# A change to a kernel

A Trainium2 kernel in Tile. Each change is traced through the code before it is run; then its result is given, and at the end why.

## The inputs

From the reference program:

~~~python
kernel_name = 'mk_gnn_preln_d1_gnn_r8_e49cb8'
_drawn_inputs = setup_inputs
def setup_inputs(seed: int=0):
    np.random.seed(seed)
    _w = jnp.asarray
    def _rec_inputs():
        import jax
        import jax.numpy as jnp
        _gk = jax.random.key(seed)
        x = -0.0003713 + 1 * jax.random.normal(jax.random.fold_in(_gk, 1), (6250, 256), jnp.float32)
        src = jax.random.randint(jax.random.fold_in(_gk, 2), (100000,), 0, 6250, jnp.int32)
        dst = jax.random.randint(jax.random.fold_in(_gk, 3), (100000,), 0, 6250, jnp.int32)
        _o = jnp.argsort(dst, stable=True)
        src = src[_o]
        dst = dst[_o]
        return (x, src, dst)
    x, src, dst = _rec_inputs()
    def _L0_gnn_setup():
        import jax, jax.numpy as jnp
        import numpy as np
        N = 6250
        E = 100000
        C = 256
        NOUT = 64
        NL = 4
        def _glorot(key, shape):
            fan_in, fan_out = (shape[-2], shape[-1])
            lim = np.sqrt(6.0 / (fan_in + fan_out)).astype(np.float32)
            return jax.random.uniform(key, shape, jnp.float32, -lim, lim)
        key = jax.random.key(seed)
        ks = jax.random.split(key, 16)
        inp = {'x': jax.random.normal(ks[0], (N, C), jnp.float32), 'src': jax.random.randint(ks[1], (E,), 0, N, jnp.int32), 'dst': jax.random.randint(ks[2], (E,), 0, N, jnp.int32), 'W1s': _glorot(ks[3], (NL - 1, C, C)), 'b1s': jax.random.normal(ks[4], (NL - 1, C), jnp.float32) * 0.01, 'W2s': _glorot(ks[5], (NL - 1, C, C)), 'b2s': jax.random.normal(ks[6], (NL - 1, C), jnp.float32) * 0.01, 'W3s': _glorot(ks[7], (NL - 1, C, C)), 'b3s': jax.random.normal(ks[8], (NL - 1, C), jnp.float32) * 0.01, 'cW1': _glorot(ks[9], (C, C)), 'cb1': jax.random.normal(ks[10], (C,), jnp.float32) * 0.01, 'cW2': _glorot(ks[11], (C, NOUT)), 'cb2': jax.random.normal(ks[12], (NOUT,), jnp.float32) * 0.01, 'cW3': _glorot(ks[13], (NOUT, C)), 'cb3': jax.random.normal(ks[14], (C,), jnp.float32) * 0.01}
        return inp
    _L0_gnn_all = _L0_gnn_setup()
    _L0_gnn_in = {k: v for k, v in _L0_gnn_all.items() if k in ('W1s', 'b1s', 'W2s', 'b2s', 'W3s', 'b3s', 'cW1', 'cb1', 'cW2', 'cb2', 'cW3', 'cb3')}
    del _L0_gnn_all
    return {'x': x, 'src': src, 'dst': dst, 'L0_gnn_W1s': _L0_gnn_in['W1s'], 'L0_gnn_b1s': _L0_gnn_in['b1s'], 'L0_gnn_W2s': _L0_gnn_in['W2s'], 'L0_gnn_b2s': _L0_gnn_in['b2s'], 'L0_gnn_W3s': _L0_gnn_in['W3s'], 'L0_gnn_b3s': _L0_gnn_in['b3s'], 'L0_gnn_cW1': _L0_gnn_in['cW1'], 'L0_gnn_cb1': _L0_gnn_in['cb1'], 'L0_gnn_cW2': _L0_gnn_in['cW2'], 'L0_gnn_cb2': _L0_gnn_in['cb2'], 'L0_gnn_cW3': _L0_gnn_in['cW3'], 'L0_gnn_cb3': _L0_gnn_in['cb3']}
def setup_inputs(seed=0):
    import zlib
    import numpy as np
    out = dict(_drawn_inputs(seed))
    spreads = {}
    factors = {'x': 36.531,
     'L0_gnn_b1s': 64.0,
     'L0_gnn_b2s': 39.015,
     'L0_gnn_b3s': 29.823,
     'L0_gnn_cb1': 200.0,
     'L0_gnn_cb2': 200.0,
     'L0_gnn_cb3': 200.0}
    for name, (base, spread) in spreads.items():
        noise = np.random.default_rng([zlib.crc32(name.encode()), seed]).standard_normal(out[name].shape)
        drawn = base * np.exp(spread * noise) if base else spread * noise
        out[name] = jnp.asarray(drawn.astype(out[name].dtype))
    for name, factor in factors.items():
        out[name] = (out[name] * factor).astype(out[name].dtype)
    return out
~~~

## The kernel

This version passes the check below. Parts that the changes do not touch are left out, as marked.

~~~python
from contextlib import ExitStack
import concourse.bass as bass
import concourse.tile as tile
from concourse import mybir
from concourse.masks import make_identity
from concourse._compat import with_exitstack
F32 = mybir.dt.float32
I32 = mybir.dt.int32
U8 = mybir.dt.uint8
F32R = mybir.dt.float32r
BF16 = mybir.dt.bfloat16
AF = mybir.ActivationFunctionType
OP = mybir.AluOpType
PSUM = bass.MemoryType.PSUM
DRAM = bass.MemoryType.DRAM
P = 128
@with_exitstack
def any_edges(
    ctx: ExitStack,
# ... lines 20 to 33 left out
    cW3: bass.AP,
    cb3: bass.AP,
    out: bass.AP,
):
    nc = tc.nc
    N, C = x.shape
    (E,) = src.shape
    NLAYER = W1s.shape[0]
    NOUT = cW2.shape[1]
    EPS = 1e-5
    KC = C // P
    NT = -(-N // P)
    LAST = N - (NT - 1) * P
# ... lines 47 to 51 left out
    AHEAD = 8
    GN = 4
    groups = [(t, min(GN, NT - t)) for t in range(0, NT, GN)]
    const = ctx.enter_context(tc.tile_pool(name="const", bufs=1))
    dram = ctx.enter_context(tc.tile_pool(name="dram", bufs=1, space=DRAM))
# ... lines 57 to 69 left out
    slots = dram.tile([P * NSLOT, 1], I32, name="slots")
    tables = [dram.tile([N + 1, C], F32, name=f"table{l}") for l in range(NLAYER + 1)]
    for tb in tables:
        nc.scalar.dma_start(out=tb[N:N + 1, :], in_=zrow)
    def rows_io(ap, t0, n, sb, load):
        whole = n if t0 + n < NT or LAST == P else n - 1
        if whole:
            d = ap[t0 * P:(t0 + whole) * P, :].rearrange("(t p) c -> p t c", p=P)
            s = sb[:, :whole, :]
            nc.sync.dma_start(out=s if load else d, in_=d if load else s)
        if whole < n:
            d = ap[(t0 + whole) * P:N, :]
            s = sb[:LAST, whole, :]
            nc.sync.dma_start(out=s if load else d, in_=d if load else s)
    def load_x(pool, t0, n):
        xt = pool.tile([P, GN, C], F32, name="xt", bufs=3)
        if t0 + n == NT and LAST < P:
            nc.vector.memset(xt[:, n - 1, :], 0.0)
        rows_io(x, t0, n, xt, True)
        return xt
    acc3 = acc.rearrange("p (t c) -> p t c", c=C)
    def norm_relu(pool):
        for t0, n in groups:
            xt = load_x(pool, t0, n)
            for i in range(n):
                stats = pool.tile([P, nc.vector.BN_STATS_DIM], F32, name="stats")
                nc.vector.bn_stats(stats, xt[:, i, :])
# ... lines 97 to 103 left out
                nc.vector.tensor_scalar(h, xt[:, i, :], mv[:, 0:1], rstd[:, 0:1],
                                        op0=OP.subtract, op1=OP.mult)
                nc.scalar.activation(acc3[:, t0 + i, :], h, AF.Relu)
            rows_io(tables[0], t0, n, acc3[:, t0:t0 + n, :], False)
    with tc.tile_pool(name="prep", bufs=1) as prep, tc.tile_pool(
        name="norm", bufs=2
    ) as norm, tc.tile_pool(
        name="prep_ps", bufs=2, space=PSUM
    ) as pps, tc.tile_pool(name="prep_ps1", bufs=1, space=PSUM) as pps1:
        fill = prep.tile([P, NSLOT], I32, name="fill")
        nc.vector.memset(fill, N * P)
# ... lines 115 to 121 left out
        nc.vector.memset(src_i, N)
# ... lines 123 to 146 left out
        before = prep.tile([P, P], F32, name="before")
        nc.vector.tensor_scalar(before, before_i, 0.0, None, op0=OP.is_gt)
# ... lines 149 to 153 left out
        for b in range(NB):
            nc.vector.tensor_scalar(eq[:, b, :], hi, float(b), None, op0=OP.is_equal,
                                    op1=OP.add, accum_out=cnt[:, b:b + 1])
# ... lines 157 to 159 left out
        nc.vector.tensor_scalar(tiles_i, tot, float(P - 1), None, op0=OP.add)
        nc.vector.tensor_scalar(tiles_i, tiles_i, 7, None, op0=OP.arith_shift_right)
        tiles = prep.tile([P, NB], F32, name="tiles")
        nc.vector.tensor_copy(tiles, tiles_i)
        ends = prep.tile([P, NB], F32, name="ends")
        nc.vector.tensor_tensor_scan(ends, ones_row[:, :NB], tiles, 0.0, op0=OP.mult, op1=OP.add)
        base = prep.tile([P, NB], F32, name="base")
        nc.vector.tensor_sub(base, ends, tiles)
        nc.vector.tensor_scalar(base, base, float(P), -1.0, op0=OP.mult, op1=OP.add)
        prior = pps1.tile([P, NB], F32, name="prior")
        nc.tensor.matmul(prior, before, cnt, start=True, stop=True)
# ... lines 171 to 174 left out
        nc.vector.tensor_scalar(tt_i[:NB], tot_t[:NB], float(P - 1), None, op0=OP.add)
# ... lines 176 to 184 left out
        for s in range(0, NSLOT, 512):
            w = min(512, NSLOT - s)
            row = pps1.tile([1, 512], F32, name="row")
            nc.tensor.matmul(row[:, :w], ones[:NT, :1], begun[:NT, s:s + w], start=True, stop=True)
            nc.vector.tensor_scalar(off[:, s:s + w], row[:, :w], -1.0, float(C),
                                    op0=OP.add, op1=OP.mult)
        rank = prep.tile([P, EC], F32, name="rank")
        nc.vector.memset(rank, 0.0)
        for b in range(NB):
            run = pps.tile([P, EC], F32, name="run")
            nc.vector.tensor_tensor_scan(run, ones_row, eq[:, b, :], base[:, b:b + 1],
                                         op0=OP.mult, op1=OP.add)
            nc.vector.copy_predicated(rank, eq[:, b, :], run)
        slot = prep.tile([P, EC], I32, name="slot")
# ... lines 199 to 201 left out
        nc.vector.tensor_scalar(slot, slot, 7, None, op0=OP.arith_shift_right)
        addr = prep.tile([P, EC], I32, name="addr")
        nc.vector.scalar_tensor_tensor(addr, lane, float(NSLOT), slot, op0=OP.mult, op1=OP.add)
        scatters = []
        for c in range(EC):
            st = nc.gpsimd.indirect_dma_start(
                out=slots[:, :],
                out_offset=bass.IndirectOffsetOnAxis(ap=addr[:, c:c + 1], axis=0),
# ... lines 210 to 212 left out
            tc.declare_no_dep(st.ins, group="scatter", reason="each edge has a slot of its own")
            tc.add_to_no_dep_group("scatter", st.ins)
            scatters.append(st.ins)
        norm_relu(norm)
        held = prep.tile([P, NSLOT], I32, name="held")
# ... lines 218 to 224 left out
        nc.vector.tensor_scalar(idx, held, 7, None, op0=OP.arith_shift_right)
# ... lines 226 to 228 left out
    wpool = ctx.enter_context(tc.tile_pool(name="weights", bufs=1))
# ... lines 230 to 247 left out
    for l in range(NLAYER):
        layers.append((
# ... lines 250 to 253 left out
    cw3 = wpool.tile([NOUT, C], F32, name="cw3")
    nc.scalar.dma_start(out=cw3, in_=cW3)
    head = (load_w("cw1", cW1), load_b("cb1", cb1), load_w("cw2", cW2), load_b("cb2", cb2),
            cw3, load_bcast("cb3", cb3))
    work = ctx.enter_context(tc.tile_pool(name="work", bufs=2))
    gath = ctx.enter_context(tc.tile_pool(name="gath", bufs=24))
    hots = ctx.enter_context(tc.tile_pool(name="hots", bufs=AHEAD + 4))
    ps_e = ctx.enter_context(tc.tile_pool(name="ps_e", bufs=3, space=PSUM))
    ps_m = ctx.enter_context(tc.tile_pool(name="ps_m", bufs=5, space=PSUM))
    def aggregate(table):
        rows, hot, at = {}, {}, {}
        def ready(j):
            rows[j] = gath.tile([P, C], F32, name="rows")
            nc.gpsimd.indirect_dma_start(
                out=rows[j], out_offset=None, in_=table[:, :],
                in_offset=bass.IndirectOffsetOnAxis(ap=idx[:, j:j + 1], axis=0),
            )
            hot[j] = hots.tile([P, P], F32, name="hot")
            nc.vector.tensor_scalar(hot[j], iota_lo, lo[:, j:j + 1], None, op0=OP.is_equal)
        with tc.manual_schedule(engines={mybir.EngineType.DVE}):
            for j in range(AHEAD):
                ready(j)
            for j in range(NTILE):
# ... lines 277 to 281 left out
                if j + AHEAD < NTILE:
                    ready(j + AHEAD)
                sums = ps_e.tile([P, C], F32, name="sums")
                nc.tensor.matmul(sums, hot.pop(j), rows.pop(j), start=True, stop=True)
                dest = acc[:, bass.ds(at[j % GR], C)]
                nc.vector.tensor_tensor(dest, dest, sums, OP.add)
    def dense(hin, k, w, b, m, width, name):
        mc = -(-m // P)
        mp = min(m, P)
        ht = work.tile([P, KC, GN * P], F32, name=name)
# ... lines 292 to 298 left out
    def mlp(weights, mid, table):
        w1, b1, w2, b2, w3, b3 = weights
        for t0, n in groups:
            width = n * P
            ht = work.tile([P, KC, GN * P], F32, name="ht")
# ... lines 304 to 311 left out
            if table is None:
                xt = load_x(work, t0, n)
                nc.gpsimd.tensor_tensor(xt[:, :n, :], xt[:, :n, :],
                                        b3[:, None, :].to_broadcast([P, n, C]), OP.add)
                o = work.tile([P, GN, C], F32, name="o")
            for i in range(0, n, 2):
                m = min(2, n - i)
                ps = ps_m.tile([P, 2, C], F32, name="ps")
                for q in range(m):
                    cols = slice((i + q) * P, (i + q + 1) * P)
                    if table is None:
                        nc.tensor.matmul(ps[:, q, :], h2[:mid, 0, cols], w3, start=True, stop=True)
                    else:
                        for c in range(KC):
                            nc.tensor.matmul(ps[:, q, :], h2[:, c, cols], w3[:, c, :],
                                             start=(c == 0), stop=(c == KC - 1))
                if table is None:
                    nc.vector.tensor_tensor(o[:, i:i + m, :], ps[:, :m, :], xt[:, i:i + m, :], OP.add)
                else:
                    nc.vector.tensor_tensor(acc3[:, t0 + i:t0 + i + m, :], ps[:, :m, :],
                                            b3[:, None, :].to_broadcast([P, m, C]), OP.add)
            if table is None:
                rows_io(out, t0, n, o, False)
            else:
                rows_io(table, t0, n, acc3[:, t0:t0 + n, :], False)
    for l in range(NLAYER):
        aggregate(tables[l])
        mlp(layers[l], C, tables[l + 1])
    aggregate(tables[NLAYER])
    mlp(head, NOUT, None)
@with_exitstack
def sorted_edges(
    ctx: ExitStack,
# ... lines 345 to 359 left out
    cW3: bass.AP,
    cb3: bass.AP,
    out: bass.AP,
):
    nc = tc.nc
    N, C = x.shape
    (E,) = src.shape
    NLAYER = W1s.shape[0]
    NOUT = cW2.shape[1]
    EPS = 1e-5
    KC = C // P
    NT = -(-N // P)
    LAST = N - (NT - 1) * P
# ... lines 373 to 376 left out
    W = 512
    AHEAD = 3
    BATCH = 4
    Q = P // 4
    TS = 9
    T = 2 * TS
    CUT = (3, 5)
    ROUNDS = [(3, 3), (4, 4), (0, 5), (1, 6), (2, 7), (None, 8)]
# ... lines 385 to 392 left out
    assert gone[-2] == panels[-1] and sorted(
        b + i for b, n in gone[:-2] + gone[-1:] + panels for i in range(n)) == list(range(NT))
    NQ = len(gone)
    PW = 4 * T
    left = [T * sum(n for _, n in gone[:q]) for q in range(NQ + 1)]
    const = ctx.enter_context(tc.tile_pool(name="const", bufs=1))
    dram = ctx.enter_context(tc.tile_pool(name="dram", bufs=1, space=DRAM))
    ps_g = ctx.enter_context(tc.tile_pool(name="ps_g", bufs=1, space=PSUM))
    ps_m = ctx.enter_context(tc.tile_pool(name="ps_m", bufs=2, space=PSUM))
    XY = const.tile([P, NT, 2 * C], F32R, name="XY")
    ident = const.tile([P, P], F32, name="ident")
    clT = const.tile([P, 2, GSUB, NSUB - S0], BF16, name="clT")
    cT, loT = clT[:, 0], clT[:, 1]
    idx = const.tile([P, left[NQ]], I32, name="idx")
    rel = const.tile([P, left[NQ]], F32, name="rel")
    colf = const.tile([P, P], F32, name="colf")
    cols = const.tile([P, HW], BF16, name="cols")
# ... lines 410 to 415 stand in the diff
        whole = n if t0 + n < NT or LAST == P else n - 1
        if whole:
            d = ap[t0 * P:(t0 + whole) * P, :].rearrange("(t p) c -> p t c", p=P)
            s = sb[:, :whole, :]
            nc.sync.dma_start(out=s if load else d, in_=d if load else s)
        if whole < n:
            for r0, r1 in ((0, LAST // 16 * 16), (LAST // 16 * 16, LAST)):
                d = ap[(t0 + whole) * P + r0:(t0 + whole) * P + r1, :]
                s = sb[r0:r1, whole, :]
                nc.sync.dma_start(out=s if load else d, in_=d if load else s)
    def load_w(name, ap, pool, queue, **kw):
        k = ap.shape[0] // P
        w = pool.tile([P, k, ap.shape[1]], F32, name=name, **kw)
        queue.dma_start(out=w, in_=ap.rearrange("(k p) n -> p k n", p=P))
        return w
    def load_biases(pool):
        R = 3 * NLAYER + 2
        rows = pool.tile([R, C], F32, name="brows", bufs=1)
        nc.gpsimd.memset(rows, 0.0)
        r = 0
        for ap in (b1s, cb1, b2s, b3s, cb2):
            n, c = ap.shape if len(ap.shape) == 2 else (1, ap.shape[0])
            nc.scalar.dma_start(out=rows[r:r + n, :c], in_=ap if len(ap.shape) == 2
# ... lines 439 to 441 left out
        def turn():
            ps = ps_m.tile([P, W], F32, name="ps")
            for k in range(KC):
                nc.tensor.transpose(ps[:, k * R:(k + 1) * R], rows[:, k * P:(k + 1) * P],
                                    ident[:R, :R])
            nc.scalar.copy(bias, ps[:, :KC * R].rearrange("p (k r) -> p k r", k=KC))
        n = NLAYER + 1
        return turn, ([bias[:, :, l] for l in range(n)],
                      [bias[:, :, n + l] for l in range(NLAYER)] + [bias[:, :, R - 1]],
                      [bias[:, :, n + NLAYER + l] for l in range(NLAYER)])
    def fused(pool, w3_aps, w1_aps):
        loaded = []
        def load(l):
            if l < NLAYER:
                loaded.append((load_w("w3", w3_aps[l], pool, nc.scalar, bufs=2),
# ... lines 457 to 459 left out
        yield
        for l in range(NLAYER):
            w3, w1 = loaded[l]
            w3t = pool.tile([P, KC, C], F32, name="w3t", bufs=1)
            for k in range(KC):
                ps = ps_m.tile([P, W], F32, name="ps")
                for i in range(KC):
                    nc.tensor.transpose(ps[:, i * P:(i + 1) * P], w3[:, i, k * P:(k + 1) * P],
                                        ident)
                nc.scalar.copy(w3t[:, k, :], ps[:, :C])
            b3b = pool.tile([P, KC, P], F32, name="b3b", bufs=1)
            nc.gpsimd.tensor_copy(b3b, b3[l][:, :, None].to_broadcast([P, KC, P]))
            yield
            w = pool.tile([P, KC + 1, C], F32, name="w31", bufs=1)
            for i in range(KC + 1):
                ps = ps_m.tile([P, W], F32, name="ps")
                for k in range(KC):
                    left = w3t[:, k, i * P:(i + 1) * P] if i < KC else b3b[:, k, :]
                    nc.tensor.matmul(ps[:, :C], left, w1[:, k, :], start=(k == 0),
                                     stop=(k == KC - 1))
                nc.scalar.copy(w[:, i, :], ps[:, :C])
            nc.sync.dma_start(out=w31d[l], in_=w.rearrange("p k c -> p (k c)"))
            load(l + 2)
            yield
    split_e = dram.tile([E + P, 2], F32, name="split_e")
    def look(pool):
# ... lines 486 to 502 left out
        yield
# ... lines 504 to 511 left out
        nc.gpsimd.tensor_scalar(edge, edge, 0.5, None, op0=OP.add)
# ... lines 513 to 516 left out
        for h in range(2):
# ... lines 518 to 521 left out
            nc.vector.tensor_scalar(junk[:NSUB, e0:e1], ps[:NSUB, :e1 - e0], low[:NSUB, 0:1], None,
                                    op0=OP.is_lt, op1=OP.add, accum_out=half[:NSUB, h:h + 1])
        at = pool.tile([P, 1], F32, name="at_f", bufs=1)
        nc.vector.tensor_tensor(at[:NSUB], half[:NSUB, 0:1], half[:NSUB, 1:2], OP.add)
        nc.vector.tensor_scalar(at[:NSUB], at[:NSUB], -1.0, float(P), op0=OP.add, op1=OP.mult)
# ... lines 527 to 537 left out
        nc.vector.scalar_tensor_tensor(two[:U, :, 0], low4[:U], 1.0, hi4[:U],
                                       op0=OP.add, op1=OP.add)
        nc.scalar.copy(two[:U, :, 1], lane[:U])
# ... lines 541 to 546 left out
        nc.gpsimd.indirect_dma_start(
            out=near_i[:NSUB, :], out_offset=None, in_=dst.rearrange("(o e) -> o e", o=1),
# ... lines 549 to 554 left out
        yield
# ... lines 556 to 561 left out
        yield
        near = pool.tile([P, NEAR], F32, name="near", bufs=1)
        nc.vector.tensor_scalar(near[:NSUB], near_i[:NSUB], low[:NSUB, 0:1], None, op0=OP.subtract)
# ... lines 565 to 569 left out
        def windows(q0, q1):
            nc.vector.tensor_scalar(starts[:, q0:q1], less[:NSUB, q0:q1], at[:NSUB, 0:1], 2.0,
                                    op0=OP.add, op1=OP.mult)
            for q in range(q0, q1):
                nc.gpsimd.indirect_dma_start(
                    out=wds[:NSUB, q, :, :].rearrange("p e t -> p (e t)"), out_offset=None,
# ... lines 576 to 579 left out
        for q0, q1, a0, a1 in ((0, 4, 11, 13), (4, 8, 13, 15), (8, 11, 15, 17)):
# ... lines 581 to 583 left out
            for q in range(q0, q1):
                nc.vector.tensor_scalar(junk[:NSUB], near[:NSUB], float(GD * q), None,
                                        op0=OP.is_lt, op1=OP.add, accum_out=less[:NSUB, q:q + 1])
            if q1 < DV:
                windows(q0, q1)
                yield
        nc.vector.tensor_scalar(less[:NSUB, DV:], less[:NSUB, DV:], -0.5, float(NEAR // 2),
                                op0=OP.mult, op1=OP.add)
        windows(8, GSUB)
        first = pool.tile([P, GSUB + 1], F32, name="first", bufs=1)
        nc.vector.tensor_scalar(first[:NSUB], less[:NSUB], at[:NSUB, 0:1], None, op0=OP.add)
        size = pool.tile([P, GSUB], F32, name="size", bufs=1)
        nc.vector.tensor_tensor(size[:NSUB], less[:NSUB, 1:], less[:NSUB, :GSUB], OP.subtract)
        yield
        both = pool.tile([P, 2], F32, name="both", bufs=1)
        sel = pool.tile([P, NQ, PW], F32, name="near_i", bufs=1)
        some = pool.tile([P, NQ, PW], F32, name="rel", bufs=1)
# ... lines 601 to 612 left out
        nc.vector.scalar_tensor_tensor(part[:PW], spread[:PW, :, 1], float(-T), spread[:PW, :, 0],
                                       op0=OP.mult, op1=OP.add)
        for q, (b, _) in enumerate(gone):
            nc.vector.tensor_scalar(part[:PW, q:q + 1], part[:PW, q:q + 1], place[:PW, 0:1],
                                    float(T * P * b), op0=OP.add, op1=OP.add)
# ... lines 618 to 621 left out
        nc.vector.tensor_tensor(skip[:PW], part[:PW], skip[:PW], OP.subtract)
        base = pool.tile([P, NQ], F32, name="base", bufs=1)
        nc.vector.tensor_scalar(base[:PW], spread[:PW, :, 1], -1.0, None, op0=OP.add)
        gds = pool.tile([P, 2, NQ, P], I32, name="near_i", bufs=1)
        gd, gs = gds[:, 0], gds[:, 1]
        for q, (_, n) in enumerate(gone):
            for w, e in ((gd, dst), (gs, src)):
                nc.gpsimd.indirect_dma_start(
                    out=w[:n * T, q, :], out_offset=None, in_=e.rearrange("(o e) -> o e", o=1),
                    in_offset=bass.IndirectOffsetOnAxis(ap=from_i[:n * T, q:q + 1], axis=1),
                )
        yield
        H = GSUB // 4
        for q0 in range(0, GSUB, H):
# ... lines 636 to 640 left out
            for t, o in ((r, cT), (wds[:, q0:q0 + H, :, 1], loT)):
# ... lines 642 to 645 left out
                nc.scalar.copy(o[:, q0:q0 + H, :],
                               ps[:, :H * NSUB].rearrange("p (q s) -> p q s", q=H)[:, :, S0:])
            yield
        fd = pool.tile([P, NQ, P], F32, name="wds", bufs=1)
        fs = pool.tile([P, NQ, P], F32, name="near", bufs=1)
        for q, (_, n) in enumerate(gone):
            nc.vector.tensor_scalar(fd[:n * T, q, :], gd[:n * T, q, :], base[:n * T, q:q + 1], None,
                                    op0=OP.subtract)
            nc.vector.scalar_tensor_tensor(fd[:n * T, q, :], colf[:n * T], skip[:n * T, q:q + 1],
                                           fd[:n * T, q, :], op0=OP.is_ge, op1=OP.mult)
            nc.scalar.copy(fs[:n * T, q, :], gs[:n * T, q, :])
        for t, o in ((fd, rel), (fs, idx)):
            ps = ps_m.tile([P, W], F32, name="ps")
            for q, (_, n) in enumerate(gone):
                nc.tensor.transpose(ps[:, left[q]:left[q + 1]], t[:n * T, q, :],
                                    ident[:n * T, :n * T])
            if o is rel:
                nc.vector.tensor_scalar(o, ps[:, :left[NQ]], -1.0, None, op0=OP.add)
            else:
                nc.vector.tensor_copy(o, ps[:, :left[NQ]])
        yield
# ... lines 667 to 673 left out
        nc.vector.tensor_scalar(size[:NSUB, 0:1], less[:NSUB, GSUB:], less[:NSUB, 0:1],
                                float(TS * P), op0=OP.subtract, op1=OP.is_gt)
        nc.vector.tensor_scalar(size[:NSUB, 1:2], less[:NSUB, Q // GD:Q // GD + 1],
                                less[:NSUB, 0:1], float(CUT[1] * P), op0=OP.subtract, op1=OP.is_gt)
        nc.vector.tensor_scalar(size[:NSUB, 2:3], less[:NSUB, Q // GD:Q // GD + 1],
                                less[:NSUB, 0:1], float(CUT[0] * P), op0=OP.subtract, op1=OP.is_lt)
# ... lines 680 to 684 left out
        nc.vector.tensor_reduce(total, bad[:1, :4], axis=mybir.AxisListType.X, op=OP.add)
        nc.vector.tensor_scalar(good, total, 0.0, None, op0=OP.is_equal)
        yield
    def normed(pool, ps_t, ps_z):
# ... lines 689 to 695 left out
        def load(t0):
# ... lines 697 to 700 left out
            rows_io(x, t0, n, xs[t0], True)
# ... lines 702 to 721 left out
        def turn(s):
            n = pairs[s][1]
            hs = h.pop(s)
# ... lines 725 to 730 left out
            nc.scalar.copy(ht[s][:, :, :n * P],
                           pt.rearrange("p (c n) -> p c n", c=KC)[:, :, :n * P])
        def times(s):
            n = pairs[s][1]
            t = ht.pop(s)
# ... lines 736 to 740 left out
        def high(s):
            i0, n = pairs[s]
            v = zp[s][:, :n * C].rearrange("p (i c) -> p i c", c=C)
            nc.scalar.copy(XY[:, i0:i0 + n, :C], v)
            zs[s] = pool.tile([P, 2, C], F32, name="zs", bufs=3)
            nc.scalar.copy(zs[s][:, :n, :], v)
        def low(s):
            i0, n = pairs[s]
            nc.vector.tensor_tensor(XY[:, i0:i0 + n, C:],
                                    zp.pop(s)[:, :n * C].rearrange("p (i c) -> p i c", c=C),
                                    XY[:, i0:i0 + n, :C].bitcast(F32), OP.subtract)
        def keep(s):
            i0, n = pairs[s]
            rows_io(tables[0], i0, n, zs.pop(s), False)
        for t0 in range(0, 4 * G, G):
            load(t0)
        yield
        for s in range(G):
            moments(s)
        yield
        for s in range(len(pairs) + 5):
            for lag, f in ((3, high), (0, scale), (1, turn), (2, times), (-G, moments), (3, low),
                           (5, keep)):
                if 0 <= s - lag < len(pairs) and (f is not moments or s - lag >= G):
# ... lines 765 to 767 left out
            yield
    with tc.manual_schedule():
        with tc.tile_pool(name="prep", bufs=2) as prep, tc.tile_pool(
            name="ps_t", bufs=2, space=PSUM
        ) as ps_t, tc.tile_pool(name="ps_z", bufs=2, space=PSUM) as ps_z:
            looked = look(prep)
            next(looked)
            rows = normed(prep, ps_t, ps_z)
            next(rows)
# ... lines 777 to 779 left out
            ahead_w = fused(prep, [W3s[l] for l in range(NLAYER)],
                            [W1s[l + 1] for l in range(NLAYER - 1)] + [cW1])
            next(ahead_w)
            next(looked)
# ... lines 784 to 786 left out
            next(looked)
            next(rows)
            turn_biases()
            for _ in ahead_w:
                pass
            for i, _ in enumerate(rows):
                if i < 3 or i % 2 == 0:
                    next(looked, None)
            for _ in looked:
                pass
        work = ctx.enter_context(tc.tile_pool(name="work", bufs=1))
        mat = {}
        weights = {}
        def load_weights(l):
            w2 = load_w("w2", W2s[l] if l < NLAYER else cW2, work, nc.sync)
            if l < NLAYER:
# ... lines 803 to 811 stand in the diff
            weights[l] = w2, w3
        batches = [(p, s, q0) for p, (b0, n) in enumerate(panels)
                   for s in range(2 * b0, 2 * (b0 + n)) for q0 in range(0, GSUB, BATCH)]
        hot = {}
        pairs = {}
        def pair(hots, k):
            if k < len(batches):
                s = batches[k][1]
                pairs[s] = hots.tile([P, 2, GSUB, 2], BF16, name="pairs", bufs=3)
                nc.scalar.copy(pairs[s], clT[:, :, :, s - S0, None].to_broadcast([P, 2, GSUB, 2]))
        def one_hot(o, values, which, n):
            shape = [P, BATCH, n // 2, 2]
            nc.vector.tensor_tensor(
                o.rearrange("p q (n t) -> p q n t", t=2),
                values.rearrange("p (n t) -> p n t", t=2)[:, None, :, :].to_broadcast(shape),
                which[:, :, None, :].to_broadcast(shape), OP.is_equal)
        def low_hot(hots, k):
            if k < len(batches):
                p, s, q0 = batches[k]
                lo = hots.tile([P, BATCH, P], BF16, name="lo", bufs=2)
                one_hot(lo, lanes, pairs[s][:, 1, q0:q0 + BATCH, :], P)
                hot[k] = [lo]
        def high_hot(hots, k):
            if k < len(batches):
                p, s, q0 = batches[k]
                hi = hots.tile([P, BATCH, HW], BF16, name="hi", bufs=2)
                one_hot(hi, cols, pairs[s][:, 0, q0:q0 + BATCH, :], HW)
                hot[k].append(hi)
        def build(hots, ats, ps_b):
            each = GSUB // BATCH
            pair(hots, 0)
            low_hot(hots, 0)
            high_hot(hots, 0)
            step = 0
            for k, (p, s, q0) in enumerate(batches):
                i, half = divmod(s - 2 * panels[p][0], 2)
                if half == 0 and q0 == 0:
                    at = ats.tile([P, NT, P], U8, name="at", bufs=2)
                lo, hi = hot.pop(k)
                if q0 == 0:
                    pair(hots, k + each)
                for q in range(0, BATCH, 2):
                    if q == 0:
                        low_hot(hots, k + 1)
                    elif q == 2:
                        high_hot(hots, k + 1)
# ... lines 858 to 865 left out
                    if step % 4:
                        nc.scalar.copy(o, v)
                    else:
                        nc.vector.tensor_copy(o, v)
                    if half and q0 + q + 2 == GSUB:
                        own = at[:, panels[p][0] + i, :]
                        nc.vector.tensor_tensor(own, own, ident, OP.add)
                        nc.sync.dma_start(out=mats[p][:, i, :], in_=at.rearrange("p h d -> p (h d)"))
                    yield
        CH = 7
        def fetch(l, p):
            n = panels[p][1]
            c = len(mat.setdefault((l, p), [])) * P
            at = chunks.tile([P, 4, CH * P], U8, name="at", bufs=4)
            nc.sync.dma_start(out=at[:, :n, :], in_=mats[p][:, :, c:c + CH * P])
            mat[l, p].extend(at[:, :n, j * P:(j + 1) * P] for j in range(CH))
        due, now, free = [], [0], [0]
        def later(n, fn):
            due.append((now[0] + n, fn))
        def tick():
            now[0] += 1
            run = [f for t, f in due if t <= now[0]]
# ... lines 888 to 899 stand in the diff
                bring()
        def bring():
            while wanted and lent[0] < BACK:
                l, j = wanted.pop(0)
                lent[0] += 1
                z = work.tile([P, 1, C], F32, name="back", bufs=BACK)
                if j == NT - 1 and LAST < P:
                    nc.vector.memset(z, 0.0)
                rows_io(tables[l + 1], j, 1, z, True)
                def back(j=j, z=z):
                    split(j, 1, z)
                    later(1, given)
                later(5, back)
        def given():
            lent[0] -= 1
            bring()
        def mlp(l, b0, n, h1, hurry):
            w = n * P
            end = l == NLAYER
            mid = NOUT if end else C
            mp = min(mid, P)
            start = max(now[0] + 2 - hurry, free[0])
            free[0] = start + (5 + (n + 1) // 2 if hurry else 8)
            h2 = []
            def second(i):
                if i == 0:
                    h2.append(work.tile([P, KC, W], F32, name="h2"))
                ps = ps_m.tile([P, W], F32, name="ps")
                for c in range(KC):
                    nc.tensor.matmul(ps[:mp, :w], weights[l][0][:, c, i * P:i * P + mp],
                                     h1[:, c, :w], start=(c == 0), stop=(c == KC - 1))
                later(2, lambda: nc.scalar.activation(h2[0][:mp, i, :w], ps[:mp, :w], AF.Relu,
                                                      bias=b2[l][:mp, i:i + 1]))
            def third(i):
# ... lines 934 to 940 stand in the diff
                    nc.vector.tensor_tensor(xt[:, :m, :], xt[:, :m, :],
                                            w3[1][:, None, :].to_broadcast([P, m, C]), OP.add)
                ps = ps_m.tile([P, W], F32, name="ps")
                for q in range(m):
                    nodes = slice((i + q) * P, (i + q + 1) * P)
                    o = ps[:, q * C:(q + 1) * C]
                    if end:
                        nc.tensor.matmul(o, h2[0][:mp, 0, nodes], w3[0], start=True, stop=True)
                    else:
                        for c in range(KC):
                            nc.tensor.matmul(o, h2[0][:, c, nodes], w3[:, c, :],
# ... lines 952 to 967 stand in the diff
                    else:
                        for j in blocks:
                            reload(l, j)
                    if sum(1 for k, _ in kept if k == l) == NT:
                        layers[l + 1].begin(now[0])
                        later(1, lambda: load_weights(l + 1))
                later(3 - hurry, store)
            def at(t, fn):
                due.append((t, fn))
            for i in range(-(-mid // P)):
                at(start + i, lambda i=i: second(i))
            for i in range(0, n, 2):
                at(start + 5 - hurry + i // 2, lambda i=i: third(i))
        class Gathered:
            def __init__(self, l):
# ... lines 983 to 985 left out
                self.blocks = [(b, n, i, left[q] + i * T)
                               for q, (b, n) in enumerate(gone) for i in range(n)
                               if l == 0 or (b, n) != panels[-1]]
                self.own = {}
                self.visits = [(g, rounds) for g in range(len(self.blocks)) for rounds in VISITS[l > 0]]
                self.n = len(self.visits)
                self.rows = {}
                self.upto = [0]
                for _, rounds in self.visits:
                    self.upto.append(self.upto[-1] + 2 * len(self.tiles(rounds)))
            @staticmethod
            def tiles(rounds):
                return sorted({k for r in rounds for k in ROUNDS[r] if k is not None})
            def begin(self, t):
                self.first = when[t] + LEAD
                self.pace = (when[self.end] - self.first) / (self.upto[-1] - self.upto[1])
            def send(self, upto):
                while self.sent < min(upto, self.n):
                    g, rounds = self.visits[self.sent]
                    if rounds[0] == 0:
                        b, _, i, _ = self.blocks[g]
                        z = work.tile([P, 1, C], F32, name="own", bufs=3)
                        if b + i == NT - 1 and LAST < P:
                            nc.vector.memset(z, 0.0)
                        rows_io(tables[self.l], b + i, 1, z, True)
# ... lines 1011 to 1021 stand in the diff
            def advance(self):
                if self.first is None:
                    return
                self.send(self.done + ahead[self.l > 0])
                while self.done < self.n and when[min(now[0], len(units))] >= self.first + (
                        self.upto[self.done + 1] - self.upto[1]) * self.pace:
                    self.add()
                    self.send(self.done + ahead[self.l > 0])
            def one_hots(self, v):
                g, rounds = self.visits[v]
# ... lines 1032 to 1038 stand in the diff
                            nc.vector.tensor_tensor(
                                hot[:, i, :, :],
                                colf[:, None, i * Q:(i + 1) * Q].to_broadcast([P, 2, Q]),
                                rel[:, o + k:o + k + TS + 1:TS, None].to_broadcast([P, 2, Q]),
                                OP.is_equal)
            def add(self):
                v = self.done
                g, rounds = self.visits[v]
                b, n, i, _ = self.blocks[g]
                if rounds[0] == 0:
                    self.sums = ps_g.tile([P, W], F32, name="sums")
                if v == 0:
                    self.one_hots(0)
                end = rounds[-1] == len(ROUNDS) - 1
# ... lines 1053 to 1063 stand in the diff
                if end:
# ... lines 1065 to 1071 stand in the diff
                def turn():
                    if g % 2 == 0:
                        self.pt = ps_g.tile([P, KC, 2 * P], F32, name="pt")
                    i = g % 2
                    for c in range(KC):
                        nc.tensor.transpose(self.pt[:, c, i * P:(i + 1) * P],
                                            u[:, c * P:(c + 1) * P], ident)
                    if i == 1 or g == n - 1:
                        for c in range(KC):
                            nc.scalar.activation(h1[:, c, (g - i) * P:(g + 1) * P],
                                                 self.pt[:, c, :(i + 1) * P], AF.Relu,
                                                 bias=b1[self.l][:, c:c + 1])
                    if g == n - 1:
                        mlp(self.l, b, n, h1, b == gone[-1][0])
                later(2 if b == gone[-1][0] else 3, turn)
        EARLY = 8
        PRE = (GSUB * panels[0][1] + EARLY) // 2
        last = [len(panels) - 1 - (l == 0) for l in range(NLAYER + 1)]
        units = [(0, -1, j) for j in range(PRE)] + [
            (l, p, j) for l in range(NLAYER + 1) for p in range(last[l] + 1) for j in range(NT)]
        ahead = [2, 3]
        LEAD, TAIL = 75, 8
        ends = [PRE + NT * sum(k + 1 for k in last[:l + 1]) for l in range(NLAYER + 1)]
        when = [0.0]
        for l, p, _ in units:
            beside = panels[p + 1][1] / 3 if l == 0 and p >= 0 else 0
            when.append(when[-1] + (panels[p][1] + 2 + beside if p >= 0 else 7))
        VISITS = [[[0, 1, 2], [3, 4, 5]], [[0, 1, 2], [3, 4, 5]]]
        layers = [Gathered(l) for l in range(NLAYER + 1)]
        ready, ring = [PRE], {}
        def prepare(u):
            while ready[0] < min(u, len(units)):
                l, p, j = units[ready[0]]
                if l and late is None:
                    return
                if j % CH == 0:
                    while len(mat.get((l, p), ())) < min(NT, j + 3 * CH):
# ... lines 1109 to 1112 left out
                a = rings.tile([P, W], F32R, name="a")
                o = a[:, :n * P].rearrange("p (i d) -> p i d", i=n)
                if l == 0 or j % 2 == 0:
                    nc.scalar.copy(o, mat[l, p][j])
# ... lines 1117 to 1120 left out
        def product(l, p, ps_a, beside):
            b0, n = panels[p]
            w = n * P
            agg = [ps_a.tile([P, W], F32, name="agg") for _ in range(KC)]
            for j in range(NT):
# ... lines 1126 to 1128 left out
                prepare(u + 1 + AHEAD)
                if beside is not None:
                    goal = goals[u - PRE]
                    while built[0] < goal:
                        next(beside)
                        built[0] += 1
                a = ring.pop(u)
# ... lines 1136 to 1141 left out
                if p == last[l]:
                    used.add((l, j))
                    reload(l, j)
            h1 = work.tile([P, KC, W], F32, name="h1", bufs=2)
            hurry = p == last[l]
            for c in range(KC):
                if hurry and c:
                    nc.vector.tensor_scalar(h1[:, c, :w], agg[c][:, :w], b1[l][:, c:c + 1], 0.0,
                                            op0=OP.add, op1=OP.max)
                else:
                    nc.scalar.activation(h1[:, c, :w], agg[c][:, :w], AF.Relu,
                                         bias=b1[l][:, c:c + 1])
            mlp(l, b0, n, h1, hurry)
        load_weights(0)
        total = GSUB * sum(n for _, n in panels)
        built, goals = [0], []
        for l, p, j in units[PRE:PRE + NT * (last[0] + 1)]:
            need = GSUB * sum(n for _, n in panels[:p + 1])
            front = (GSUB * panels[p + 1][1]) * min(j + 1, NT - 2 * CH - 3) // (NT - 2 * CH - 3)
            even = GSUB * panels[0][1] + EARLY + (
                total - GSUB * panels[0][1] - EARLY) * (p * NT + j + 1) // ((last[0] + 1) * NT - 2)
            goals.append(min(total, max(need + front, even)))
        late = None
        chunks = ctx.enter_context(tc.tile_pool(name="chunks", bufs=1))
# ... lines 1166 to 1172 stand in the diff
            layers[0].begin(0)
            layers[0].send(ahead[0])
            beside = build(hots, ats, ps_b)
            while now[0] < PRE:
                for _ in range(2):
                    next(beside)
                    built[0] += 1
                tick()
                layers[0].advance()
                if built[0] == GSUB * panels[0][1]:
                    for _ in range(3):
                        fetch(0, 0)
            for p in range(last[0] + 1):
# ... lines 1186 to 1193 stand in the diff
                product(l, p, ps_a, None)
        while due:
            tick()
            layers[NLAYER].advance()
@with_exitstack
def kernel_body(
    ctx: ExitStack,
    tc: tile.TileContext,
    x: bass.AP,
    src: bass.AP,
    dst: bass.AP,
    W1s: bass.AP,
    b1s: bass.AP,
    W2s: bass.AP,
# ... lines 1208 to 1214 left out
    cW3: bass.AP,
    cb3: bass.AP,
    out: bass.AP,
):
    nc = tc.nc
    keep = ctx.enter_context(tc.tile_pool(name="keep", bufs=1))
    good = keep.tile([1, 1], I32, name="good")
    rest = (x, src, dst, W1s, b1s, W2s, b2s, W3s, b3s, cW1, cb1, cW2, cb2, cW3, cb3, out)
# ... lines 1223 to 1230 left out
def kernel(**inputs):
# ... lines 1232 to 1236 left out
    for name in _INS:
        a = _np.ascontiguousarray(inputs[name])
        arrays[f"in_{name}_dram"] = a
        args.append(nc.dram_tensor(f"in_{name}_dram", a.shape, mybir.dt.from_np(a.dtype), kind="ExternalInput").ap())
    shape, dtype = _OUT
    args.append(nc.dram_tensor("out_0_dram", shape, mybir.dt.from_np(_np.dtype(dtype)), kind="ExternalOutput").ap())
# ... lines 1243 to 1246 left out
~~~

## The check

Each version is built for the chip and then run in the instruction-level simulator with its race detector on. The run must end, and the outputs must be finite and agree with the reference within bounds. A version can fail by a data race, a semaphore race, a deadlock, NaN or inf, wrong values, a read of memory that it has not written, or a refusal by the build. The simulator fills memory that was never written with NaN and refuses most reads of bytes that still belong to an earlier tile. Tile gives a tile its slot at its first write; tiles of one tag take their slots in the order in which the code first writes them, while other ready work may be reordered; a deadlock over slots is found when the kernel is built. The race detector takes semaphore waits and drains, with what follows from them, as order. Queue order serves between TensorE's matmuls and transposes, except in the row-tile case below; on another engine it does not order a compute instruction's write after an earlier compute instruction's read, whatever the distance. It also counts as data races, when nothing orders them, two engines on one PSUM bank and 32-partition quadrant, reads included; two matmuls from different row tiles of one tiling mode into one bank and quadrant; and two Pool instructions in which different Q7 cores both read or both write the same 16 partitions, the cores being counted from each operand's start partition. A wait on an engine's compute instruction covers its earlier compute instructions. Most reads of SBUF or PSUM bytes last written under another tensor's name are refused, padding included.

## Change 1, to the kernel above

~~~diff
--- before.py
+++ after.py
@@ -410,6 +410,7 @@
     lanes = const.tile([P, P], BF16, name="lanes")
     eps = const.tile([P, 1], F32, name="eps")
     tables = [dram.tile([N, C], F32, name=f"table{l}") for l in range(NLAYER + 1)]
+    thirds = [dram.tile([N, 3 * C], BF16, name=f"thirds{l}") for l in range(1, NLAYER + 1)]
     w31d = [dram.tile([P, (KC + 1) * C], F32, name=f"w31_{l}") for l in range(NLAYER)]
     mats = [dram.tile([P, n, NT * P], U8, name=f"mat{p}") for p, (_, n) in enumerate(panels)]
     def rows_io(ap, t0, n, sb, load):
@@ -803,9 +804,9 @@
                 w3 = work.tile([P, KC + 1, C], F32, name="w3")
                 nc.sync.dma_start(out=w3.rearrange("p k c -> p (k c)"), in_=w31d[l])
             else:
-                w3 = late.tile([NOUT, C], F32, name="cw3", bufs=1)
-                nc.sync.dma_start(out=w3, in_=cW3)
-                row = late.tile([P, C], F32, name="cb3r", bufs=1)
+                w3 = work.tile([P, KC + 1, C], F32, name="w3")
+                nc.sync.dma_start(out=w3[:NOUT, 0, :], in_=cW3)
+                w3, row = w3[:NOUT, 0, :], w3[:, 1, :]
                 nc.sync.dma_start(out=row, in_=bass.AP(tensor=cb3.tensor, offset=cb3.offset,
                                                        ap=[[0, P], [1, C]]))
                 w3 = (w3, row)
@@ -888,12 +889,44 @@
             due[:] = [(t, f) for t, f in due if t > now[0]]
             for f in run:
                 f()
+            one_step()
         used, kept, wanted, lent = set(), set(), [], [0]
         BACK = 3
         def split(j, m, z):
             nc.scalar.copy(XY[:, j:j + m, :C], z[:, :m, :])
             later(1, lambda: nc.vector.tensor_tensor(XY[:, j:j + m, C:], z[:, :m, :],
                                                      XY[:, j:j + m, :C].bitcast(F32), OP.subtract))
+        thirding, waiting = [], []
+        def in_thirds(l, j, z, of):
+            tri = work.tile([P, 1, 3 * C], BF16, name="tri", bufs=2)
+            t = [tri[:, 0, i * C:(i + 1) * C] for i in range(3)]
+            nc.scalar.copy(t[0], z)
+            yield
+            left = work.tile([P, C], F32, name="left", bufs=1)
+            nc.vector.tensor_tensor(left, z, t[0], OP.subtract)
+            yield
+            nc.scalar.copy(t[1], left)
+            yield
+            nc.vector.tensor_tensor(t[2], left, t[1], OP.subtract)
+            rows_io(thirds[l - 1], j, 1, tri, False)
+        def one_step():
+            for a in list(thirding):
+                a[1] += 1
+                if next(a[0], True):
+                    thirding.remove(a)
+            if waiting and (not thirding or thirding[-1][1] > 1):
+                a = waiting.pop(0)
+                job = in_thirds(*a)
+                next(job)
+                thirding.append([job, 1, a[3]])
+        def finish_thirds(upto):
+            while any(a[-1] <= upto for a in thirding + waiting):
+                one_step()
+        made = [0]
+        def rows_tile():
+            made[0] += 1
+            finish_thirds(made[0] - 3)
+            return work.tile([P, 2, C], F32, name="zz", bufs=3)
         def reload(l, j):
             if (l, j) in used and (l, j) in kept and l < NLAYER:
                 wanted.append((l, j))
@@ -934,7 +967,7 @@
                 m = min(2, n - i)
                 w3 = weights[l][1]
                 if end:
-                    xt = late.tile([P, 2, C], F32, name="xt", bufs=3)
+                    xt = late.tile([P, 2, C], F32, name="xt", bufs=2)
                     if b0 + i + m == NT and LAST < P:
                         nc.vector.memset(xt[:, m - 1, :], 0.0)
                     rows_io(x, b0 + i, m, xt, True)
@@ -952,16 +985,20 @@
                                              start=(c == 0), stop=(c == KC - 1))
                 v = ps[:, :m * C].rearrange("p (q c) -> p q c", c=C)
                 if end:
-                    z = late.tile([P, 2, C], F32, name="z", bufs=2)
+                    z = rows_tile()
                     later(2, lambda: nc.vector.tensor_tensor(z[:, :m, :], v, xt[:, :m, :], OP.add))
                     later(4, lambda: rows_io(out, b0 + i, m, z, False))
                     return
-                z = work.tile([P, 2, C], F32, name="zz", bufs=3)
+                z = rows_tile()
+                of = made[0]
                 later(2, lambda: nc.vector.tensor_tensor(
                     z[:, :m, :], v, w3[:, KC:, :].to_broadcast([P, m, C]), OP.add))
                 def store():
+                    blocks = range(b0 + i, b0 + i + m)
+                    waiting.extend((l + 1, j, z[:, j - b0 - i, :], of) for j in blocks)
+                    if hurry:
+                        finish_thirds(of)
                     rows_io(tables[l + 1], b0 + i, m, z, False)
-                    blocks = range(b0 + i, b0 + i + m)
                     kept.update((l, j) for j in blocks)
                     if all((l, j) in used for j in blocks):
                         split(b0 + i, m, z)
@@ -1011,11 +1048,15 @@
                         self.own[g] = z
                     for k in self.tiles(rounds):
                         for h in range(2):
-                            t = gath.tile([P, C], F32, name="rows")
+                            if self.l:
+                                t = gath.tile([P, 3 * C], BF16, name="rows")
+                            else:
+                                t = gath.tile([P, C], F32, name="rows")
                             self.rows[g, h, k] = t
                             o = self.blocks[g][3] + h * TS + k
                             nc.gpsimd.indirect_dma_start(
-                                out=t, out_offset=None, in_=tables[self.l][:, :],
+                                out=t, out_offset=None,
+                                in_=thirds[self.l - 1][:, :] if self.l else tables[0][:, :],
                                 in_offset=bass.IndirectOffsetOnAxis(ap=idx[:, o:o + 1], axis=0),
                             )
                     self.sent += 1
@@ -1032,7 +1073,7 @@
                 o = self.blocks[g][3]
                 self.hots = {}
                 for r in rounds:
-                    hot = work.tile([P, 2, 2, Q], F32, name="hot", bufs=6)
+                    hot = gath.tile([P, 2, 2, Q], BF16 if self.l else F32, name="hot", bufs=6)
                     for i, k in enumerate(ROUNDS[r]):
                         if k is not None:
                             self.hots[r, i] = hot[:, i, :, :]
@@ -1053,11 +1094,19 @@
                 for r in rounds:
                     for h in range(2):
                         for m, k in enumerate(ROUNDS[r]):
-                            if k is not None:
-                                nc.tensor.matmul(
-                                    self.sums[(2 * h + m) * Q:(2 * h + m + 1) * Q, :C],
-                                    self.hots[r, m][:, h, :], self.rows[g, h, k], start=(r == 0),
-                                    stop=(r == (len(ROUNDS) - 2 if m == 0 else len(ROUNDS) - 1)))
+                            if k is None:
+                                continue
+                            o = self.sums[(2 * h + m) * Q:(2 * h + m + 1) * Q, :]
+                            t = self.rows[g, h, k]
+                            stop = r == (len(ROUNDS) - 2 if m == 0 else len(ROUNDS) - 1)
+                            if self.l:
+                                nc.tensor.matmul(o, self.hots[r, m][:, h, :], t[:, :2 * C],
+                                                 start=(r == 0), stop=False)
+                                nc.tensor.matmul(o[:, :C], self.hots[r, m][:, h, :], t[:, 2 * C:],
+                                                 start=False, stop=stop)
+                            else:
+                                nc.tensor.matmul(o[:, :C], self.hots[r, m][:, h, :], t,
+                                                 start=(r == 0), stop=stop)
                 self.done += 1
                 if self.done < self.n:
                     self.one_hots(self.done)
@@ -1065,7 +1114,11 @@
                     self.finish(b, n, i, self.sums, self.own.pop(g))
             def finish(self, b, n, g, sums, own):
                 u = work.tile([P, C], F32, name="u", bufs=1)
-                later(1, lambda: nc.vector.tensor_tensor(u, sums[:, :C], own[:, 0, :], OP.add))
+                def gather_up():
+                    nc.vector.tensor_tensor(u, sums[:, :C], own[:, 0, :], OP.add)
+                    if self.l:
+                        nc.vector.tensor_tensor(u, sums[:, C:], u, OP.add)
+                later(1, gather_up)
                 if g == 0:
                     self.h1 = work.tile([P, KC, W], F32, name="h1", bufs=2)
                 h1 = self.h1
@@ -1166,7 +1219,7 @@
         with tc.tile_pool(name="hots", bufs=1) as hots, tc.tile_pool(
             name="ats", bufs=1
         ) as ats, tc.tile_pool(name="rings", bufs=AHEAD + 2) as rings, tc.tile_pool(
-            name="gath", bufs=24
+            name="gath", bufs=12
         ) as gath, tc.tile_pool(
             name="ps_a", bufs=2, space=PSUM
         ) as ps_a, tc.tile_pool(name="ps_b", bufs=2, space=PSUM) as ps_b:
@@ -1186,8 +1239,8 @@
                 product(0, p, ps_a, beside)
             assert next(beside, None) is None and built[0] == total
         late = ctx.enter_context(tc.tile_pool(name="late", bufs=1))
-        rings = ctx.enter_context(tc.tile_pool(name="rings2", bufs=AHEAD + 4))
-        gath = ctx.enter_context(tc.tile_pool(name="gath2", bufs=26))
+        rings = ctx.enter_context(tc.tile_pool(name="rings2", bufs=AHEAD + 3))
+        gath = ctx.enter_context(tc.tile_pool(name="gath2", bufs=16))
         ps_a = ctx.enter_context(tc.tile_pool(name="ps_a2", bufs=4, space=PSUM))
         for l in range(1, NLAYER + 1):
             for p in range(last[l] + 1):
~~~

### Trace

1. The hunks, in order.
 - H1: new DRAM tiles `thirds1..`, [N, 3C] BF16.
 - H2: `load_weights` last layer: `cw3`/`cb3r` move from `late` into `work` tag `w3`.
 - H3: `tick` ends in `one_step()`. New `in_thirds` (tags `tri` bufs=2, `left` bufs=1), `finish_thirds`, `rows_tile` (tag `zz`, bufs=3).
 - H4: `xt` in `late` goes from 3 to 2 buffers.
 - H5: the end layer uses `zz`; `store` queues thirds jobs, and a hurried one drains them.
 - H6: gathers for l>0 read `thirds[l-1]` into BF16 [P, 3C] rows.
 - H7: `hot` moves to `gath`, BF16 for l>0.
 - H8: two matmuls per tile for l>0, over 512 and then 256 columns of `sums`.
 - H9: `gather_up` adds both halves of `sums`.
 - H10: `gath` 24 to 12, `rings2` one fewer, `gath2` 26 to 16.

2. H1 and H6, who writes `thirds`. `rows_io(thirds[l - 1], j, 1, tri, False)` is called with l already l+1 from `store`, so layer 0 output goes to `thirds[0]`, and Gathered(1) reads `thirds[0]`. The last block has LAST = 6250 - 48*128 = 106, so `rows_io` writes rows 0..96 and 96..106 from `sb[r0:r1, 0, :]`. Both sides are BF16, so no cast is asked of the sync queue. Do all thirds writes precede the first gather in the code? In a hurried mlp `finish_thirds(of)` runs before `kept.update` and `begin`. A job of an unhurried mlp queued earlier has a smaller `of`, and the test `a[-1] <= upto` covers it. A thirding entry is `[job, 1, a[3]]` and a waiting entry ends in `of`, so `a[-1]` is right for both. This closes.

3. H2. `w3` has shape [P, KC+1, C] = [P, 3, 256]; `w3[:NOUT, 0, :]` and `w3[:, 1, :]` are written by DMA. The reader takes `w3[0]` on 64 partitions and `w3[1][:, None, :]`. Both are written before use.

4. H10 and H7, slots of `rows`. Rounds [0,1,2] use k = {0,3,4,5}, 8 tiles over both h; rounds [3,4,5] use {1,2,6,7,8}, 10 tiles. Layer 0 sends 2 visits ahead, 18 tiles against 12 slots. Can this lock? Gather 13 waits on matmuls of visit 0. Those are on TensorE and need only visit 0's gathers, already issued earlier on the Pool queue. One visit needs at most 10, which fits in 12 and in 16. The wait crosses engines and points to work that does not depend on the waiting gather. No cycle shows.

5. Space. `work` gains 2*1536 + 1024 = 4096 bytes and loses 6*512 = 3072 with `hot`. Phase 0 `gath` goes from 24576 to 12288 + 3072 = 15360. Later, `gath2` goes from 26624 to 24576 + 1536, `late` loses 1024 + 1024 + 2048 + 4096, and `rings2` loses 2048. The total falls in both phases.

6. H8. `o` spans 512 fp32, one 2 KiB bank, and each (h, m) owns one 32-partition quadrant. The `start=(r == 0)` matmul covers all 512 columns, so its clear and write cover both halves. The next matmul with start=False adds the low part to columns :C. No matmul over columns C: has stop=True; the Trainium skill's PSUM page says that on hardware `last_mm` has no observable effect and a synchronised read within a group is allowed. Values: hi + low land in :C and mid in C:, and `gather_up` adds both to `own`. Three BF16 parts carry about 24 bits, so accuracy holds.

7. H4 and `zz` slots. With n=4 the two thirds of one mlp come on consecutive ticks, and the next mlp starts 7 or 8 ticks on. Tile A0's store is 3 ticks after it is made, before the tile three later is made at about +8. So the thirds job of tile m-3 is already in `waiting` when `finish_thirds(made[0] - 3)` runs. `xt` has its last read 2 ticks on, before a third one is loaded. Both close.

8. H3, the stepping of `in_thirds`. Its stages are: S0 `nc.scalar.copy(t[0], z)`; S1 allocate `left` and write it on VectorE; S2 `nc.scalar.copy(t[1], left)` on ScalarE; S3 `nc.vector.tensor_tensor(t[2], left, t[1], OP.subtract)` on VectorE. A store with m=2 queues two jobs at once, A = (j) and B = (j+1).
 - Call 0: `thirding` is empty, A runs S0, entry [A, 1].
 - Call 1: A's count becomes 2 and it runs S1, which writes left#A. Then `thirding[-1][1] > 1` is 2 > 1, so B runs S0, entry [B, 1].
 - Call 2: A runs S2, count 3. B's count becomes 2 and it runs S1, which writes left#B.
 - Call 3: A runs S3, which reads left#A. B runs S2.

9. Does one `left` slot allow this? The tag is `name="left", bufs=1`. At call 2 the VectorE write of left#B needs the slot of left#A released. left#A's last accessor is A's S3, a VectorE instruction issued at call 3, after the left#B write. The order on VectorE is: write left#A, write left#B, read left#A, read left#B. The first write of left#B waits for a read that stands behind it on the same engine.

10. Could the scheduler move A's S3 in front? `work = ctx.enter_context(...)` and everything below it is indented inside `with tc.manual_schedule():`, which names no engine subset, so the written order stands on VectorE. Unlike step 4, the awaited instruction is on the waiting instruction's own queue, so no other engine can free it. Could `finish_thirds` avoid the overlap? It only repeats `one_step()`, with the same interleaving. Could B be absent? `for i in range(0, n, 2)` with `m = min(2, n - i)` gives m = 2 for any block group with n >= 2, and `waiting.extend` queues both blocks. Layer 0 does this on its first such store, so the cycle is met on every schedule.

11. `tri` with bufs=2, for completeness. A third job C starts its S0 on ScalarE at call 3 of a longer queue. It waits for A's tri store, which follows A's S3 on VectorE; A's S3 needs A's S2, earlier on ScalarE. The certain fault lies with `left`.

12. Weighing. Values, space, PSUM use, table order and gather slots all hold. The certain fault is the single `left` slot under two overlapping jobs on an in-order VectorE. A slot cycle is found when the kernel is built, before any run. The forecast is a deadlock over the slot of `left`.

Verdict before the run: it deadlocks (chance of passing: 5 in 100).

### Result

The version deadlocked.

~~~text
DeadlockException: Deadlock detected!
Tile left_3076 (needed by I-3077, InstTensorTensor from kernel.py::906) is waiting for a slot of tag 'left' (without tag= or offset=, a tile's tag is its name) of pool 'work' (bufs=1); all of that tag's slots are held by left_3052.
Tile tri_3078 (needed by I-3079, InstTensorCopy from kernel.py::903) is waiting for a slot of tag 'tri' (without tag= or offset=, a tile's tag is its name) of pool 'work' (bufs=2); all of that tag's slots are held by tri_3034, tri_3054.
Tile rows_3117 (needed by I-3120, InstDMACopy from kernel.py::1057) is waiting for a slot of tag 'rows' (without tag= or offset=, a tile's tag is its name) of pool 'gath' (bufs=12); all of that tag's slots are held by rows_2906, rows_2910, rows_2914, rows_2918, rows_2922, rows_2926, rows_2930, rows_2934, rows_3101, rows_3105, rows_3109, rows_3113.
If the tiles on a line above must be live at the same time, raise bufs= for their tag or give some of them another tag.
  line 1296, in kernel: with tile.TileContext(nc) as tc:
~~~

## Trying a fix

Steps 8 to 10 found this: left_3076 is B's `left`, and the one slot is held by A's left_3052. The same staggering leaves tri_3078 waiting behind tri_3034 and tri_3054. A repair must supply two `left` slots and, for three staggered jobs, three `tri` slots.

~~~diff
--- before.py
+++ after.py
@@ -899,9 +899,9 @@
         thirding, waiting = [], []
         def in_thirds(l, j, z, of):
-            tri = work.tile([P, 1, 3 * C], BF16, name="tri", bufs=2)
+            tri = work.tile([P, 1, 3 * C], BF16, name="tri", bufs=3)
             t = [tri[:, 0, i * C:(i + 1) * C] for i in range(3)]
             nc.scalar.copy(t[0], z)
             yield
-            left = work.tile([P, C], F32, name="left", bufs=1)
+            left = work.tile([P, C], F32, name="left", bufs=2)
             nc.vector.tensor_tensor(left, z, t[0], OP.subtract)
             yield
~~~

A job starts at most once per call. A's last stage comes first in call 3, ahead of C's `left` write and D's `tri` write, so two and three slots make every such wait point backward. The cost is 1024 + 1536 = 2560 bytes per partition, less than the change frees in either phase. Left are the 12 and 16 `rows` slots and columns C: of `sums`, over which no matmul has stop=True; neither shows a fault on the printed lines. Chance of passing: 84 in 100.

The patched version passed the check.

The run confirms that the patch cures the fault with the jobs still overlapping, at 2560 more bytes per partition; the patched version was not run on a chip. "A repair must supply two `left` slots" is too strong: starting the next job a call later would also put A's last read first. No run tested the `left` edit without the `tri` edit, so the need for the third `tri` slot is not proven. The 12 and 16 `rows` slots built as they stand.

## Why change 1 failed

Under `tc.manual_schedule()` each engine keeps the written order, so a tile's first write may not need a slot that only a later instruction of its own engine releases. `one_step()` starts a job on every call while any are waiting, and `bufs=1` for `left` is one slot too few for that. Before the change nothing wrote `left` or `tri`: `store` wrote the table straight from `zz`, and no such jobs overlapped.

On a chip. The build stops while the instructions are being ordered, so no program exists and nothing reaches a chip.

The trace in hindsight. Steps 8 to 10 decided it: B's `left` write is put before A's last read on VectorE.

Step 11 is false in "starts its S0 on ScalarE at call 3": B's count is already 2 at call 2, so the third job starts then, right after the second `left` write.

Step 10 rests on left-out panel sizes for n >= 2.

Step 4's words "need only visit 0's gathers" are false: those matmuls also read the one-hots that VectorE writes, so a stopped VectorE can keep the `rows` slots held. Its finding on `rows` stands: the patched version passes with 12 and 16 slots, though two visits ask for 18 and three for up to 28. The `rows` line of the message was a consequence of the stopped engines.

To carry over. When generator jobs are interleaved call by call under a manual schedule, write out the merged order per engine, count the tiles of each tag that are live at once, and check that the last use of the tile whose slot is reused stands neither behind the next first write of that tag on the same engine, nor behind work on another engine that waits for that write. A last use that is written later on another engine is safe where nothing it needs waits for that write.
